# A change to a kernel

A Trainium2 kernel in raw Bass. Each change is traced through the code before it is run; then its result is given, and at the end why.

## The inputs

From the reference program:

~~~python
kernel_name = 'mk_lm_tower_d1_tok_ids512_r4_4ccd8a'
~~~

The reference program's inputs, by name, type and shape:

~~~text
x: int32 [8, 1024]
L0_tok_emb_2: float32 [25000, 128]
L0_tok_emb_3: float32 [25000, 128]
L0_tok_emb_4: float32 [25000, 128]
L0_tok_proj_w: float32 [128, 384]
L0_tok_proj_b: float32 [128]
L0_attn_w_k: float32 [128, 128]
L0_attn_w_v: float32 [128, 128]
L0_attn_w_q: float32 [128, 128]
L0_attn_W0: float32 [128, 256]
L0_attn_W1: float32 [256, 128]
L0_ffn_Wr: float32 [128, 8]
L0_ffn_br: float32 [8]
L0_ffn_W1: float32 [8, 128, 512]
L0_ffn_W2: float32 [8, 128, 512]
L0_ffn_W3: float32 [8, 512, 128]
~~~

## The kernel

This version passes the check below. Parts that the changes do not touch are left out, as marked.

~~~python
import math
from contextlib import ExitStack
import concourse.bass as bass
from concourse import mybir
P = 128
BATCH, SEQ = 8, 1024
TOK = BATCH * SEQ
D = 128
H = 256
F = 512
E = 8
NGRAM = 3
VOCAB = 25000
CHUNK = 64
NCHUNK = SEQ // CHUNK
NT = TOK // P
GT = 4
GTOK = GT * P
NG = TOK // GTOK
GPS = SEQ // GTOK
NS = NT + E - 1
ROW = 132
RSTD, NMR, SCORE = 128, 129, 130
RING = 8
WPARTS = 8
WCOLS = 2 * E * F // WPARTS
PART = 8
LAG = 6
ALPHA, LR, DECAY = 0.1, 0.01, 0.9
EPS = 1e-5
TINY = 2.0 ** -60
GRAD = -LR * 2.0 / (BATCH * CHUNK * D)
MAGIC = float(0x5F3759DF)
SKIP = float(1 << 20)
BIG = 3.0e38
def wait(eng, sem, value):
    if isinstance(value, int) and value <= 0:
        return
    eng.wait_ge(sem, value)
def tower(nc, x, emb2, emb3, emb4, proj_w, proj_b, w_k, w_v, w_q, W0, W1, Wr, br, F1, F2, F3, out):
    f32, bf16, i32 = mybir.dt.float32, mybir.dt.bfloat16, mybir.dt.int32
    f32r = mybir.dt.float32r
    ALU, ACT, AX = mybir.AluOpType, mybir.ActivationFunctionType, mybir.AxisListType.X
    tables = [emb2, emb3, emb4]
    ctx = ExitStack()
    with ctx:
        def sb(name, shape, dt=f32):
            return ctx.enter_context(nc.sbuf_tensor(name, shape, dt))
        def sem(name):
            return ctx.enter_context(nc.semaphore(name))
        colf = sb("colf", [P, P])
        colb = sb("colb", [P, P], bf16)
        rowf = sb("rowf", [P, 1])
        ident = sb("ident", [P, P])
        before = sb("before", [P, P], bf16)
        ones_bf = sb("ones_bf", [P, P], bf16)
        decay = sb("decay", [P, GPS, GT])
        lastp = sb("lastp", [P, 1])
        tiny_c = sb("tiny_c", [P, 1])
        rowp1 = sb("rowp1", [P, 1])
# ... lines 61 to 76 left out
        with nc.sbuf_tensor("xnF_all", [P, TOK], f32) as xnF_all, nc.sbuf_tensor("up_w", [P, 2 * E * F], f32) as up_w:
# ... lines 78 to 84 left out
        logits = sb("logits", [P, NT, E])
        work = sb("work", [P, 16384])
        at = [0]
        def carve(cols, dt=f32):
            a = at[0]
            at[0] += cols
            assert at[0] <= 16384, at[0]
            v = work[:, a:a + cols]
            return v if dt is f32 else v.bitcast(dt)
# ... lines 94 to 109 left out
        nmr = sb("nmr", [P, 2 * GT])
        at[0] = 0
        x2t = [carve(GTOK).rearrange("p (t d) -> p t d", t=GT) for _ in range(2)]
        route_at = at[0]
        act2 = [carve(2 * GTOK) for _ in range(2)]
        x2f = [carve(GTOK) for _ in range(2)]
        at[0] = route_at
        fE = NT * E
        big3 = lambda v: v.rearrange("p (j e) -> p j e", e=E)
        iota_e = big3(carve(fE))
        eqm, cand, lg2 = big3(carve(fE)), big3(carve(fE)), big3(carve(fE))
        oh0, oh1, ohm = (big3(carve(fE // 2, bf16)) for _ in range(3))
        incl, base = big3(carve(fE)), big3(carve(fE))
        m1, m2, t0, t1, imax, ex, den, s0, s1, pos = (carve(NT) for _ in range(10))
        slot_a, slot_b = carve(NT), carve(NT)
        pos_i, a_i, b_i = (carve(NT, i32) for _ in range(3))
        ones_f = carve(NT)
        full0, full1, k0, k1, kk, cx = carve(E), carve(E), carve(1), carve(1), carve(E), carve(1)
        nt_f, nt_i, nt_c, first = carve(E), carve(E, i32), carve(E), carve(E)
        starts = carve(NS * E).rearrange("p (a e) -> p a e", e=E)
        tile_e = carve(NS)
        NSP = NS + 1
        oh_b = carve(NT * P // 2, bf16).rearrange("p (j b) -> p j b", b=P)
        val_a = carve(NT * NSP, bf16).rearrange("p (j v a) -> p j v a", v=2, a=NSP)
        slot_v = sb("slot_v", [P, NSP])
        val0 = sb("val0", [P, NSP])
        slot_idx = sb("slot_idx", [P, NSP, 2], i32)
        slot_if = slot_idx[:].rearrange("p a v -> p (a v)")
        exp_idx = sb("exp_idx", [P, NSP], i32)
        at[0] = 0
# ... lines 140 to 148 left out
        HW = P + 3
        at[0] = 0
# ... lines 151 to 153 left out
        pz = ctx.enter_context(nc.psum_tensor("pz", [P, 1024], f32))
        pa = ctx.enter_context(nc.psum_tensor("pa", [P, 1024], f32))
        pe_ = [ctx.enter_context(nc.psum_tensor(f"pe{k}", [P, 512], f32)) for k in range(2)]
        ph = ctx.enter_context(nc.psum_tensor("ph", [P, 512], f32))
        pg = ctx.enter_context(nc.psum_tensor("pg", [P, 512], f32))
        rows_d = nc.dram_tensor("rows_d", (TOK, ROW), f32).ap()
        s_x, s_w, s_f, s_row = sem("x_loaded"), sem("weights_loaded"), sem("experts_loaded"), sem("rows_stored")
        s_const, s_pool0, s_hz = sem("constants_made"), sem("iotas_made"), sem("x_zeroed")
# ... lines 162 to 179 left out
        s_pair = sem("pair_scales_made")
        s_bn2, s_ag2, s_nw2, s_xn2 = sem("stats2_made"), sem("stats2_joined"), sem("newton2_step"), sem("normed2")
        s_x2T, s_x2F, s_lg, s_lgs = (sem(n) for n in ("normed2_transposed", "normed2_copied", "logits_in_psum", "logits_copied"))
        s_rt, s_top, s_rtact, s_cnt, s_rank, s_ohm, s_rows = (sem(n) for n in (
            "route_step", "top_two_found", "score_exp", "choices_counted", "ranks_in_psum", "choice_ready", "rows_ready"))
        s_onehot, s_slots, s_table = sem("one_hots_made"), sem("slots_in_psum"), sem("slot_table_made")
        s_is = sem("slot_indices_copied")
        s_got = [sem(f"rows_gathered{k}") for k in range(RING)]
# ... lines 188 to 193 left out
        def alone(eng, sem, value):
            if not isinstance(value, int):
                value = eng.to_reg(value)
            eng.wait_ge(s_const, 1)
            eng.wait_ge(sem, value)
        NSTEP = 12
        block = ctx.enter_context(nc.Block())
        def in_pairs(eng, body, lag=0):
            for i in range(1 + lag):
                body(i, i == 0, False)
            with eng.Fori(1 + lag, NG // 2 - 1) as i:
                body(i, False, False)
            body(NG // 2 - 1, False, True)
        def in_rings(eng, body):
            n = (NS + RING - 1) // RING
            body(0, True, False)
            with eng.Fori(1, n - 1) as i:
                body(i, False, False)
            body(n - 1, False, True)
        @block.sync
        def _(sp):
# ... lines 215 to 217 left out
            sp.dma_start(xw[1:NT, 0:2], xt[0:NT - 1, P - 2:P]).then_inc(s_x, 16)
            sp.dma_start(xw[0:NT - 1, 2 + P:3 + P], xt[1:NT, 0:1], allow_slow_non_contiguous=True).then_inc(s_x, 16)
            for dst, src in ((proj_s[:], proj_w), (wk_s[:], w_k), (wv_s[:], w_v), (wq_s[:], w_q), (w0_s[:], W0),
                             (w1_s[:], W1.rearrange("(c p) d -> p c d", p=P)), (wr_s[:], Wr),
# ... lines 222 to 226 left out
            sp.dma_start(f3_s[:], F3.rearrange("e (c p) d -> p e c d", p=P)).then_inc(s_f, 16)
            def keep(i, first, last):
                for par in range(2):
                    g = 2 * i + par
                    sp.wait_ge(s_xF, g + 1)
                    sp.dma_start(xnF_all[:, bass.ds(g * GTOK, GTOK)], xnF[par]).then_inc(s_xall[par], 16)
            in_pairs(sp, keep)
            sp.wait_ge(s_rows, 1)
            sp.dma_start(rows_d.rearrange("(j p) c -> p j c", p=P), rows[:]).then_inc(s_row, 16)
        @block.gpsimd
        def _(pool):
            nc.gpsimd.memset(xw[:], 0).then_inc(s_hz, 1)
            nc.gpsimd.iota(colf[:], pattern=[[1, P]], base=0, channel_multiplier=0,
                           allow_small_or_imprecise_dtypes=True).then_inc(s_pool0, 1)
            nc.gpsimd.iota(rowf[:], pattern=[[0, 1]], base=0, channel_multiplier=1,
                           allow_small_or_imprecise_dtypes=True).then_inc(s_pool0, 1)
            pool.wait_ge(s_idx, 1)
            def gathers(i, first, last):
                for par in range(2):
                    g = 2 * i + par
                    for n in range(NGRAM):
                        wait(pool, s_eT[n], g - 1)
                    nc.gpsimd.tensor_copy(idx_g[par][:], idx_all[:, :, bass.ds(g * GT, GT)]).then_inc(s_icopy[par], 1)
                    alone(pool, s_icopy[par], i + 1)
                    for n in range(NGRAM):
# ... lines 252 to 254 left out
                                in_offset=bass.IndirectOffsetOnAxis(ap=idx_g[par][:, n, t:t + 1], axis=0),
                            ).then_inc(s_gath[par][n], 16)
            in_pairs(pool, gathers)
            pool.wait_ge(s_lgs, NG)
            nc.gpsimd.iota(iota_e, pattern=[[0, NT], [1, E]], base=0, channel_multiplier=0,
                           allow_small_or_imprecise_dtypes=True).then_inc(s_pool0, 1)
            nc.gpsimd.iota(starts, pattern=[[1, NS], [0, E]], base=0, channel_multiplier=0,
                           allow_small_or_imprecise_dtypes=True).then_inc(s_pool0, 1)
            for c in range(WPARTS):
                C = slice(c * WCOLS, (c + 1) * WCOLS)
                pool.wait_ge(s_wh, c + 1)
                nc.gpsimd.tensor_tensor(up_l[:, C], up_w[:, C], up_h[:, C].bitcast(f32), ALU.subtract).then_inc(s_wl, 1)
            pool.wait_ge(s_table, 1)
            pool.wait_ge(s_row, 16)
            def gather(a, k, i):
                if not (isinstance(a, int) and a < RING):
                    pool.wait_ge(s_put[k % 2], 16 * ((a - RING) // 2 + 1) if isinstance(a, int)
                                 else 16 * (i * (RING // 2) + (k - RING) // 2 + 1))
                nc.gpsimd.tensor_copy(idx_s[k][:], slot_if[:, bass.ds(2 * a, 2)]).then_inc(s_is, 1)
                alone(pool, s_is, a + 1)
                nc.gpsimd.indirect_dma_start(
                    out=got[k][:], out_offset=None, in_=rows_d,
                    in_offset=bass.IndirectOffsetOnAxis(ap=idx_s[k][:, 0:1], axis=0)).then_inc(s_got[k], 16)
            def scatter(a, k):
                alone(pool, s_o, a + 1)
                nc.gpsimd.indirect_dma_start(
                    out=out.rearrange("b s d -> (b s) d"), in_=outs[k % 2],
                    out_offset=bass.IndirectOffsetOnAxis(ap=idx_s[k][:, 1:2], axis=0), in_offset=None,
                    bounds_check=TOK - 1, oob_is_err=False).then_inc(s_put[k % 2], 16)
            def move(i, first, last):
                for k in range(RING):
                    a = RING * i + k
                    if not (last and a >= NS):
                        gather(a, k, i)
                    if not (first and k < LAG):
                        scatter(a - LAG, (k - LAG) % RING)
# ... lines 291 to 294 left out
            for par in range(2):
                pool.wait_ge(s_put[par], 16 * ((NS - par + 1) // 2))
        @block.scalar
        def _(act):
            act.wait_ge(s_w, 16 * 9)
            nc.scalar.mul(nwv[:], wv_s[:], -1.0).then_inc(s_wTs, 1)
            act.wait_ge(s_wT, 1)
            nc.scalar.copy(projT[:], pz[:, 0:NGRAM * D].rearrange("p (n d) -> p n d", n=NGRAM)).then_inc(s_wTs, 1)
            nc.scalar.copy(wkT[:], pa[:, 0:D]).then_inc(s_wTs, 1)
            nc.scalar.copy(wqT[:], pa[:, D:2 * D]).then_inc(s_wTs, 1)
            nc.scalar.copy(w1T[:], pa[:, 2 * D:2 * D + H]).then_inc(s_wTs, 1)
            act.wait_ge(s_wkz, 1)
            nc.scalar.copy(wkz[:], ph[:, 0:H]).then_inc(s_wkzs, 1)
            def emb_copy(g, par, n):
                lo = (0 if par else 1 if n < 2 else 2)
                hi = GTOK - (1 if par and n > 0 else 0)
                act.wait_ge(s_eT[n], g + 1)
                wait(act, s_h0, g - 1)
                nc.scalar.copy(embF[par][:, n, lo:hi], pe_[(NGRAM * par + n) % 2][:, lo:hi]).then_inc(s_eF[n], 1)
            def normed_copy(g, par, i):
                act.wait_ge(s_xT, g + 1)
                wait(act, s_m, 2 * (g - 1))
                wait(act, s_xall[par], 16 * i)
                nc.scalar.copy(xnF[par], ph[:]).then_inc(s_xF, 1)
# ... lines 319 to 347 left out
            def memory(i, first, last):
                slot(2 * i, 0, i, first, True, not last)
                slot(2 * i + 1, 1, i, False, not last, not last)
            in_pairs(act, memory)
            pq = [pz, pa]
            def queries_gelu(g, par):
                act.wait_ge(s_q, g + 1)
                wait(act, s_h1, g - 1)
                nc.scalar.activation(act2[par], pq[par][:], ACT.Gelu).then_inc(s_a2, 1)
            def norm2(g, par, pairs):
                alone(act, s_pair, pairs)
                wait(act, s_x2T, g - 1)
                for t in range(GT):
                    c = par * GT + t
                    ins = nc.scalar.activation(x2t[par][:, t, :], rowsf[:, bass.ds((g * GT + t) * ROW, D)],
                                               ACT.Identity, bias=nmr[:, c:c + 1], scale=rstd[:, c:c + 1])
                ins.then_inc(s_xn2, 1)
            def x2_copy(g, par):
                act.wait_ge(s_x2T, g + 1)
                wait(act, s_lg, g - 1)
                nc.scalar.copy(x2f[par], pe_[par][:]).then_inc(s_x2F, 1)
            queries_gelu(0, 0)
            def recall(i, first, last):
                queries_gelu(2 * i + 1, 1)
                if not (isinstance(i, int) and i < 2):
                    x2_copy(2 * i - 3, 1)
                if not first:
                    norm2(2 * i - 2, 0, i)
                    norm2(2 * i - 1, 1, i)
                if not last:
                    queries_gelu(2 * i + 2, 0)
                if not first:
                    x2_copy(2 * i - 2, 0)
# ... lines 381 to 387 left out
            for c in range(WPARTS):
                C = slice(c * WCOLS, (c + 1) * WCOLS)
                nc.scalar.copy(up_h[:, C], up_w[:, C]).then_inc(s_wh, 1)
            act.wait_ge(s_top, 1)
            nc.scalar.activation(ex, den, ACT.Exp).then_inc(s_rtact, 1)
            act.wait_ge(s_table, 1)
            def norm_rows(a, k, turn):
                act.wait_ge(s_got[k], 16 * (turn + 1))
                wait(act, s_xgT, a - 1)
                nc.scalar.activation(xg[k % 2], got[k][:, 0:D], ACT.Identity, bias=got[k][:, NMR:NMR + 1],
                                     scale=got[k][:, RSTD:RSTD + 1]).then_inc(s_xg, 1)
            norm_rows(0, 0, 0)
            norm_rows(1, 1, 0)
            def experts(i, first, last):
                for k in range(RING):
                    a = RING * i + k
# ... lines 404 to 408 left out
                    wait(act, s_hid, a - 1)
                    nc.scalar.copy(u1s[k % 2], (pz, pa)[k % 2][:, 0:F]).then_inc(s_u1, 1)
                    act.wait_ge(s_hid, a + 1)
                    wait(act, s_eaT, a - 1)
# ... lines 413 to 415 left out
        def _(dve):
            v = nc.vector
            steps = {}
            def link(ins, s):
                steps[s] = steps.get(s, 0) + 1
                ins.then_inc(s, 1)
                dve.wait_ge(s, steps[s])
            dve.wait_ge(s_pool0, 2)
            v.tensor_scalar(ident[:], colf[:], rowf[:], None, ALU.is_equal)
            v.tensor_scalar(before[:], colf[:], rowf[:], None, ALU.is_gt)
            v.tensor_scalar(lastp[:], rowf[:], float(P - 1), None, ALU.is_equal)
            v.memset(ones_bf[:], 1.0)
            v.tensor_copy(colb[:], colf[:])
# ... lines 429 to 442 left out
            def mod(dst, src, done=s_hstep):
                link(v.tensor_scalar(qi, src, 1.0 / VOCAB, None, ALU.mult), s_hstep)
                link(v.scalar_tensor_tensor(rr, qi, -float(VOCAB), src, ALU.mult, ALU.add), s_hstep)
                link(v.tensor_scalar(tt, rr, 0.0, float(VOCAB), ALU.is_lt, ALU.mult), s_hstep)
                link(v.tensor_tensor(rr, rr, tt, ALU.add), s_hstep)
                link(v.tensor_scalar(tt, rr, float(VOCAB), -float(VOCAB), ALU.is_ge, ALU.mult), s_hstep)
                link(v.tensor_tensor(dst, rr, tt, ALU.add), done)
# ... lines 450 to 459 left out
            v.tensor_copy(idx_all[:], pg[:, 0:NGRAM * NT].rearrange("p (n j) -> p n j", n=NGRAM)).then_inc(s_idx, 1)
            def newton(var, n, g, s, between=None):
                k = [0]
                ve_, se, ya_, yb_, r_ = (t[:, 0:n] for t in (ve, seed, ya, yb, rstd))
                def step(ins):
                    k[0] += 1
                    ins.then_inc(s, 1)
                    dve.wait_ge(s, g * NSTEP + k[0])
# ... lines 468 to 477 left out
            def bn(g, s_in, s_a, s_b, at_=0):
                alone(dve, s_in, g + 1)
                for t in range(GT):
                    ins = v.bn_stats(stats[:, t, :], rowsf[:, bass.ds((g * GT + t) * ROW, D)])
                ins.then_inc(s_a, 1)
                alone(dve, s_a, g + 1)
                for t in range(GT):
                    ins = v.bn_aggr(mv[:, at_ + t, :], stats[:, t, :])
                ins.then_inc(s_b, 1)
                dve.wait_ge(s_b, g + 1)
            def emb_copy(g, par):
                lo, hi = (1, GTOK) if par == 0 else (0, GTOK - 1)
                dve.wait_ge(s_eT[1], g + 1)
                wait(dve, s_h0, g - 1)
                v.tensor_copy(embF[par][:, 1, lo:hi], pe_[(NGRAM * par + 1) % 2][:, lo:hi]).then_inc(s_eF[1], 1)
            def h0_rows(g):
                dve.wait_ge(s_h0, g + 1)
                v.tensor_tensor(rows[:, bass.ds(g * GT, GT), 0:D], ph[:].rearrange("p (t d) -> p t d", t=GT),
                                bias_bc[:].unsqueeze(1).to_broadcast([P, GT, D]), ALU.add).then_inc(s_h0s, 1)
                bn(g, s_h0s, s_bn, s_ag)
            def norm(g, par):
                wait(dve, s_g0, g - 1)
                for t in range(GT):
                    ins = v.tensor_scalar(xnT[par][:, t, :], rowsf[:, bass.ds((g * GT + t) * ROW, D)],
                                          mv[:, t, 0:1], rstd[:, t:t + 1], ALU.subtract, ALU.mult)
                ins.then_inc(s_xn, 1)
# ... lines 504 to 510 left out
            def residual(g, par, h):
                dve.wait_ge(s_m, 2 * g + h + 1)
                v.tensor_tensor(res_t[:, h * H:(h + 1) * H].rearrange("p (t d) -> p t d", t=2),
                                pa[:, h * GTOK:h * GTOK + H].rearrange("p (t d) -> p t d", t=2),
                                decay[:, par, 2 * h:2 * h + 2].unsqueeze(2).to_broadcast([P, 2, D]), ALU.mult).then_inc(s_res, 1)
            def slot(g, par, is_first, has1, has2):
# ... lines 517 to 532 left out
                wait(dve, s_da, g)
                v.tensor_copy(halves(res_f[:]), halves(pa[:])[:, :, H:2 * H]).then_inc(s_rF, 1)
                dve.wait_ge(s_n1, g + 1)
                dve.wait_ge(s_r, g + 1)
# ... lines 537 to 544 left out
                wait(dve, s_g0, g)
                v.tensor_tensor(dz, num, pa[:], ALU.mult).then_inc(s_dz, 1)
            def memory(i, first, last):
                slot(2 * i, 0, first, True, not last)
                slot(2 * i + 1, 1, False, not last, not last)
            in_pairs(dve, memory)
            dve.wait_ge(s_g0, NG)
            dve.wait_ge(s_g1, NG)
            v.tensor_copy(g0raw[:], pg[:, 0:H]).then_inc(s_ups, 1)
            v.tensor_copy(g1T[:], pg[:, H:2 * H]).then_inc(s_ups, 1)
# ... lines 555 to 560 left out
            v.tensor_copy(wqz[:], pe_[1][:, 0:H]).then_inc(s_ups, 1)
            def logits_copy(g):
                dve.wait_ge(s_lg, g + 1)
                v.tensor_tensor(logits[:, bass.ds(g * GT, GT), :], pg[:, 0:GT * E].rearrange("p (t e) -> p t e", t=GT),
                                br_bc[:].unsqueeze(1).to_broadcast([P, GT, E]), ALU.add).then_inc(s_lgs, 1)
            def recall(i, first, last):
                for par in range(2):
                    g = 2 * i + par
# ... lines 569 to 580 left out
                        dve.wait_ge(s_pair, i + 1)
                        v.tensor_copy(rows[:, pair, NMR:NMR + 1], nmr[:].unsqueeze(2))
            in_pairs(dve, recall, 2)
            for g in range(NG - 4, NG):
                logits_copy(g)
            def b3(a):
                return a.unsqueeze(2).to_broadcast([P, NT, E])
            def red(dst, src, op):
                return v.tensor_reduce(dst, src, AX, op)
            rt = lambda ins: link(ins, s_rt)
            dve.wait_ge(s_lgs, NG)
            dve.wait_ge(s_pool0, 4)
            rt(red(m1, logits[:], ALU.max))
            lg = logits[:]
            for m, t, oh, nxt in ((m1, t0, oh0, lg2), (m2, t1, oh1, None)):
                rt(v.tensor_tensor(eqm, lg, b3(m), ALU.is_equal))
                rt(v.scalar_tensor_tensor(cand, eqm, -float(E), iota_e, ALU.mult, ALU.add))
                rt(red(t, cand, ALU.min))
                rt(v.tensor_tensor(oh, cand, b3(t), ALU.is_equal))
                if nxt is not None:
                    rt(v.scalar_tensor_tensor(nxt, oh, -BIG, lg, ALU.mult, ALU.add))
                    rt(red(m2, nxt, ALU.max))
                    lg = nxt
            link(v.tensor_tensor(den, m2, m1, ALU.subtract), s_top)
            dve.wait_ge(s_rtact, 1)
            rt(v.tensor_scalar(den, ex, 1.0, None, ALU.add))
            rt(v.reciprocal(s0, den))
            rt(v.tensor_tensor(s1, ex, s0, ALU.mult))
            dve.wait_ge(s_cnt, 1)
            rt(v.tensor_reduce(full0, pz[:, 0:fE].rearrange("p (j e) -> p e j", e=E), AX, ALU.add))
            rt(v.tensor_reduce(full1, pz[:, 512:512 + fE].rearrange("p (j e) -> p e j", e=E), AX, ALU.add))
            for full, oh, k in ((full0, oh0, k0), (full1, oh1, k1)):
                rt(v.tensor_scalar(full, full, float(TOK), None, ALU.is_ge))
                rt(v.tensor_tensor(kk, full, oh[:, NT - 1, :], ALU.mult))
                rt(v.tensor_reduce(k, kk, AX, ALU.add))
                rt(v.tensor_tensor(k, k, lastp[:], ALU.mult))
            rt(v.tensor_scalar(imax, t0, float(E), None, ALU.add))
            rt(v.tensor_scalar(pos, t1, float(E), None, ALU.add))
            L = slice(NT - 1, NT)
            for idx, k in ((imax, k0), (pos, k1)):
                rt(v.tensor_scalar(kk[:, 0:1], k, -1.0, 1.0, ALU.mult, ALU.add))
                rt(v.tensor_tensor(idx[:, L], idx[:, L], kk[:, 0:1], ALU.mult))
            rt(v.tensor_tensor(imax, imax, pos, ALU.max))
            link(v.tensor_tensor(ohm, iota_e, b3(imax), ALU.is_equal), s_ohm)
            rt(v.tensor_tensor(kk[:, 0:1], s0[:, L], k0, ALU.mult))
            rt(v.tensor_tensor(kk[:, 1:2], s1[:, L], k1, ALU.mult))
            rt(v.tensor_tensor(cx, kk[:, 0:1], kk[:, 1:2], ALU.add))
            rt(v.tensor_tensor(pos, s0, s1, ALU.add))
            rt(v.tensor_tensor(s0[:, L], s0[:, L], kk[:, 0:1], ALU.subtract))
            rt(v.tensor_tensor(s1[:, L], s1[:, L], kk[:, 1:2], ALU.subtract))
            rt(v.tensor_tensor(pos[:, L], s0[:, L], s1[:, L], ALU.add))
            rt(v.tensor_copy(rows[:, :, SCORE], pos))
            lr = rows[:, NT - 1, :]
            rt(v.scalar_tensor_tensor(lr[:, 0:D], x2t[1][:, GT - 1, :], cx, lr[:, 0:D], ALU.mult, ALU.add))
            rt(v.tensor_scalar(kk[:, 0:1], lr[:, RSTD:RSTD + 1], cx, 1.0, ALU.mult, ALU.add))
            rt(v.reciprocal(kk[:, 1:2], kk[:, 0:1]))
            link(v.tensor_scalar(lr[:, RSTD:NMR + 1], lr[:, RSTD:NMR + 1], kk[:, 1:2], None, ALU.mult), s_rows)
            rt(v.memset(ones_f, 1.0))
            dve.wait_ge(s_rank, 1)
            tot = pa[:, 512:512 + fE].rearrange("p (j e) -> p j e", e=E)
            for e in range(E):
# ... lines 642 to 646 left out
            rt(v.tensor_tensor_scan(nt_c, ones_f[:, 0:E], nt_f, 0.0, ALU.mult, ALU.add))
            rt(v.tensor_tensor(first, nt_c, nt_f, ALU.subtract))
            rt(v.tensor_scalar(nt_f, first, float(P), None, ALU.mult))
            rt(v.tensor_tensor(base, incl, tot, ALU.subtract))
            rt(v.tensor_tensor(base, base, pa[:, 0:fE].rearrange("p (j e) -> p j e", e=E), ALU.add))
            rt(v.tensor_tensor(base, base, nt_f.unsqueeze(1).to_broadcast([P, NT, E]), ALU.add))
            rt(v.tensor_tensor(base, base, ohm, ALU.mult))
            rt(red(pos, base, ALU.add))
            rt(v.tensor_copy(pos_i, pos))
            rt(v.tensor_scalar(a_i, pos_i, 7, None, ALU.arith_shift_right))
            rt(v.tensor_scalar(b_i, pos_i, P - 1, None, ALU.bitwise_and))
            rt(v.tensor_copy(slot_a, a_i))
            rt(v.tensor_copy(slot_b, b_i))
            for j in range(NT):
                v.tensor_scalar(oh_b[:, j, :], colb[:], slot_b[:, j:j + 1], None, ALU.is_equal)
                v.tensor_scalar(val_a[:, j, 0, :], colb[:, 0:NSP], slot_a[:, j:j + 1], float(j), ALU.is_equal, ALU.mult)
                ins = v.tensor_scalar(val_a[:, j, 1, :], colb[:, 0:NSP], slot_a[:, j:j + 1], rowp1[:], ALU.is_equal, ALU.mult)
                if (j + 1) % PART == 0:
                    ins.then_inc(s_onehot, 1)
            rt(v.tensor_tensor(starts, starts, first.unsqueeze(1).to_broadcast([P, NS, E]), ALU.is_ge))
            rt(v.tensor_reduce(tile_e, starts, AX, ALU.add))
            rt(v.tensor_scalar(exp_idx[:, 0:NS], tile_e, -1.0, None, ALU.add))
            dve.wait_ge(s_slots, 1)
# ... lines 670 to 674 left out
            def in_copy(a, k):
                dve.wait_ge(s_xgT, a + 1)
                wait(dve, s_u, 2 * a - 2)
                v.tensor_copy(xg_h[k % 2][:], ph[:, 0:P]).then_inc(s_xgH, 1)
                dve.wait_ge(s_xgH, a + 1)
                v.tensor_tensor(xg_l[k % 2][:], ph[:, 0:P], xg_h[k % 2][:].bitcast(f32), ALU.subtract).then_inc(s_xgF, 1)
            def gelu_copy(a, k):
                dve.wait_ge(s_eaT, a + 1)
                wait(dve, s_y, a - 1)
                v.tensor_copy(act_eF[k % 2], pe_[0][:]).then_inc(s_eaF, 1)
            def out_rows(a, k, i):
                dve.wait_ge(s_y, a + 1)
                if isinstance(a, int):
                    wait(dve, s_put[k % 2], 16 * ((a - 2) // 2 + 1))
                else:
                    dve.wait_ge(s_put[k % 2], 16 * (i * (RING // 2) + (k - 2) // 2 + 1))
                r = got[k % RING]
                v.scalar_tensor_tensor(outs[k % 2], pe_[1][:, 0:D], r[:, SCORE:SCORE + 1], r[:, 0:D],
                                       ALU.mult, ALU.add).then_inc(s_o, 1)
            in_copy(0, 0)
            in_copy(1, 1)
            def experts(i, first_, last_):
                for k in range(RING):
                    a = RING * i + k
                    if not (last_ and a >= NS):
                        dve.wait_ge(s_u, 2 * a + 2)
                        dve.wait_ge(s_u1, a + 1)
                        wait(dve, s_ea, a - 1)
                        v.tensor_tensor(hid[k % 2], u1s[k % 2], (pz, pa)[k % 2][:, F:2 * F], ALU.mult).then_inc(s_hid, 1)
                    if not (first_ and k < 1) and not (last_ and a - 1 >= NS):
                        gelu_copy(a - 1, k - 1)
# ... lines 706 to 714 left out
        def _(pe):
# ... lines 716 to 722 left out
            tr(pa[:, 2 * D:3 * D], w1_s[:, 0, :], ident[:])
            tr(pa[:, 3 * D:4 * D], w1_s[:, 1, :], ident[:]).then_inc(s_wT, 1)
            pe.wait_ge(s_hash, 1)
            tr(pg[:, 0:NT], h2[:, 2:2 + P], ident[0:NT, 0:NT])
# ... lines 727 to 732 left out
            def emb_T(g, par, i, which=range(NGRAM)):
                for n in which:
                    pe.wait_ge(s_gath[par][n], 16 * GT * (i + 1))
                    wait(pe, s_eF[(n + 1) % NGRAM], g if n < 2 else g + 1)
                    for t in range(GT):
                        ins = tr(pe_[(NGRAM * par + n) % 2][:, t * P:(t + 1) * P], gath[par][:, n, t, :], ident[:])
                    ins.then_inc(s_eT[n], 1)
            def h0_mm(g, par):
                for n in range(NGRAM):
                    pe.wait_ge(s_eF[n], g + 1)
                wait(pe, s_xF, g)
                for t in range(GT):
                    for n in range(NGRAM):
                        ins = mm(ph[:, t * P:(t + 1) * P], embF[par][:, n, t * P:(t + 1) * P], projT[:, n, :],
                                 start=(n == 0), stop=(n == NGRAM - 1))
                ins.then_inc(s_h0, 1)
            def xn_T(g, par):
                pe.wait_ge(s_xn, g + 1)
                for t in range(GT):
                    ins = tr(ph[:, t * P:(t + 1) * P], xnT[par][:, t, :], ident[:])
                ins.then_inc(s_xT, 1)
            def grad0(g, par, start):
                pe.wait_ge(s_dz, g + 1)
                for t in range(GT):
                    ins = mm(pg[:, 0:H], xnT[par][:, t, :], dz[:, t * H:(t + 1) * H],
                             start=False, stop=False, skip_group_check=True)
                ins.then_inc(s_g0, 1)
# ... lines 760 to 762 left out
            def slot(g, par, i, is_first, has1, has2):
# ... lines 764 to 781 left out
                for h in range(2):
                    for t in (2 * h, 2 * h + 1):
                        T = slice(t * P, (t + 1) * P)
# ... lines 785 to 810 left out
            def memory(i, first, last):
                slot(2 * i, 0, i, first, True, not last)
                slot(2 * i + 1, 1, i, False, not last, not last)
# ... lines 814 to 819 left out
            pe.wait_ge(s_ups, 3)
            mm(pe_[1][:, 0:H], wqT[:], fw0[:], start=True, stop=True).then_inc(s_up, 1)
            pe.wait_ge(s_ups, 5)
            for par in range(2):
                pe.wait_ge(s_xall[par], 16 * (NG // 2))
            pq = [pz, pa]
            def query(g, par):
                wait(pe, s_a2, g - 1)
                for c in range(2):
                    ins = mm(pq[par][:, c * GTOK:(c + 1) * GTOK], wqz[:, c * P:(c + 1) * P],
                             xnF_all[:, bass.ds(g * GTOK, GTOK)], start=True, stop=True)
                ins.then_inc(s_q, 1)
            def x2_T(g, par):
                pe.wait_ge(s_xn2, g + 1)
                wait(pe, s_x2F, g)
                for t in range(GT):
                    ins = tr(pe_[par][:, t * P:(t + 1) * P], x2t[par][:, t, :], ident[:])
                ins.then_inc(s_x2T, 1)
            def logit_mm(g, par):
                pe.wait_ge(s_x2F, g + 1)
                wait(pe, s_lgs, g)
                for t in range(GT):
                    ins = mm(pg[:, t * E:(t + 1) * E], x2f[par][:, t * P:(t + 1) * P], wr_s[:], start=True, stop=True)
                ins.then_inc(s_lg, 1)
            def h1_mm(g, par):
                pe.wait_ge(s_a2, g + 1)
                wait(pe, s_h1s, g)
                for t in range(GT):
                    for c in range(2):
                        ins = mm(ph[:, t * P:(t + 1) * P], act2[par][:, c * GTOK + t * P:c * GTOK + (t + 1) * P],
                                 fw1[:, c, :], start=(c == 0), stop=(c == 1))
                ins.then_inc(s_h1, 1)
            query(0, 0)
            def recall(i, first, last):
                behind = not (isinstance(i, int) and i < 2)
                query(2 * i + 1, 1)
# ... lines 856 to 871 left out
            x2_T(NG - 1, 1)
            logit_mm(NG - 2, 0)
            logit_mm(NG - 1, 1)
            pe.wait_ge(s_top, 1)
            mm(pz[:, 0:fE], ones_bf[:], oh0, start=True, stop=True)
            mm(pz[:, 512:512 + fE], ones_bf[:], oh0, start=True, stop=False)
            mm(pz[:, 512:512 + fE], ones_bf[:], oh1, start=False, stop=True).then_inc(s_cnt, 1)
            pe.wait_ge(s_ohm, 1)
            mm(pa[:, 0:fE], before[:], ohm, start=True, stop=True)
            mm(pa[:, 512:512 + fE], ones_bf[:], ohm, start=True, stop=True).then_inc(s_rank, 1)
            for j in range(NT):
                if j % PART == 0:
                    pe.wait_ge(s_onehot, j // PART + 1)
                ins = mm(pe_[0][:, 0:2 * NSP], oh_b[:, j, :], val_a[:, j, :, :].rearrange("p v a -> p (v a)"),
                         start=(j == 0), stop=(j == NT - 1))
# ... lines 887 to 889 left out
            def in_T(a, k):
                pe.wait_ge(s_xg, a + 1)
                wait(pe, s_xgF, a)
                tr(ph[:, 0:P], xg[k % 2], ident[:]).then_inc(s_xgT, 1)
            def expert_of(a):
                return pe.value_load(exp_idx[0:1, bass.ds(a, 1)], min_val=0, max_val=E - 1)
            def down(a, k, e):
                pe.wait_ge(s_eaF, a + 1)
                wait(pe, s_o, a)
                for c in range(4):
                    ins = mm(pe_[1][:, 0:D], act_eF[k % 2][:, c * P:(c + 1) * P], f3_f[:, bass.ds(e * F + c * D, D)],
                             start=(c == 0), stop=(c == 3))
                ins.then_inc(s_y, 1)
            def gelu_T(a, k):
                pe.wait_ge(s_ea, a + 1)
                wait(pe, s_eaF, a)
                for c in range(4):
                    ins = tr(pe_[0][:, c * P:(c + 1) * P], act_e[k % 2][:, c * P:(c + 1) * P], ident[:])
                ins.then_inc(s_eaT, 1)
            in_T(0, 0)
            in_T(1, 1)
            def experts(i, first, last):
                e = {0: expert_of(RING * i)}
                for k in range(RING):
                    a = RING * i + k
                    if not (last and a >= NS):
# ... lines 916 to 919 left out
                        for h in range(2):
                            W = bass.ds(e[k] * F + h * E * F, F)
                            to = pu[:, h * F:(h + 1) * F]
                            mm(to, x_h, up_h[:, W], start=True, stop=False)
                            mm(to, x_h, up_l[:, W], start=False, stop=False)
                            mm(to, x_l, up_h[:, W], start=False, stop=True).then_inc(s_u, 1)
                    if k + 1 < RING and not (last and a + 1 >= NS):
                        e[k + 1] = expert_of(a + 1)
# ... lines 928 to 939 left out
_INS = ['x', 'L0_tok_emb_2', 'L0_tok_emb_3', 'L0_tok_emb_4', 'L0_tok_proj_w', 'L0_tok_proj_b', 'L0_attn_w_k',
        'L0_attn_w_v', 'L0_attn_w_q', 'L0_attn_W0', 'L0_attn_W1', 'L0_ffn_Wr', 'L0_ffn_br', 'L0_ffn_W1',
        'L0_ffn_W2', 'L0_ffn_W3']
_OUTS = [((BATCH, SEQ, D), 'float32')]
def kernel(**inputs):
# ... lines 945 to 950 left out
    for name in _INS:
        a = _np.ascontiguousarray(inputs[name])
        arrays[f"in_{name}_dram"] = a
        args.append(nc.dram_tensor(f"in_{name}_dram", a.shape, _mybir.dt.from_np(a.dtype), kind="ExternalInput").ap())
    for i, (shape, dtype) in enumerate(_OUTS):
        dt = _mybir.dt.from_np(_np.dtype(dtype))
        args.append(nc.dram_tensor(f"out_{i}_dram", shape, dt, kind="ExternalOutput").ap())
# ... lines 958 to 961 left out
~~~

## The check

Each version is built for the chip and then run in the instruction-level simulator with its race detector on. The run must end, and the outputs must be finite and agree with the reference within bounds. A version can fail by a data race, a semaphore race, a deadlock, NaN or inf, wrong values, a read of memory that it has not written, or a refusal by the build. The simulator fills memory that was never written with NaN and refuses most reads of bytes that still belong to an earlier tile. The race detector takes semaphore waits and drains, with what follows from them, as order. Queue order serves between TensorE's matmuls and transposes, except in the row-tile case below; on another engine it does not order a compute instruction's write after an earlier compute instruction's read, whatever the distance. It also counts as data races, when nothing orders them, two engines on one PSUM bank and 32-partition quadrant, reads included; two matmuls from different row tiles of one tiling mode into one bank and quadrant; and two Pool instructions in which different Q7 cores both read or both write the same 16 partitions, the cores being counted from each operand's start partition. A wait on an engine's compute instruction covers its earlier compute instructions. Most reads of SBUF or PSUM bytes last written under another tensor's name are refused, padding included.

## Change 1, to the kernel above

~~~diff
--- before.py
+++ after.py
@@ -24,7 +24,7 @@
 RING = 8
 WPARTS = 8
 WCOLS = 2 * E * F // WPARTS
-PART = 8
+PART = 16
 LAG = 6
 ALPHA, LR, DECAY = 0.1, 0.01, 0.9
 EPS = 1e-5
@@ -53,6 +53,7 @@
         rowf = sb("rowf", [P, 1])
         ident = sb("ident", [P, P])
         before = sb("before", [P, P], bf16)
+        iota_m = sb("iota_m", [P, E])
         ones_bf = sb("ones_bf", [P, P], bf16)
         decay = sb("decay", [P, GPS, GT])
         lastp = sb("lastp", [P, 1])
@@ -116,21 +117,27 @@
         at[0] = route_at
         fE = NT * E
         big3 = lambda v: v.rearrange("p (j e) -> p j e", e=E)
-        iota_e = big3(carve(fE))
+        oh_a_at = at[0]
         eqm, cand, lg2 = big3(carve(fE)), big3(carve(fE)), big3(carve(fE))
-        oh0, oh1, ohm = (big3(carve(fE // 2, bf16)) for _ in range(3))
+        oh01 = carve(fE, bf16).rearrange("p (j v e) -> p j v e", v=2, e=E)
+        ohm = big3(carve(fE // 2, bf16))
         incl, base = big3(carve(fE)), big3(carve(fE))
-        m1, m2, t0, t1, imax, ex, den, s0, s1, pos = (carve(NT) for _ in range(10))
-        slot_a, slot_b = carve(NT), carve(NT)
+        m1, m2, imax, ex, den, s0, s1, pos = (carve(NT) for _ in range(8))
+        t01 = carve(2 * NT).rearrange("p (j v) -> p j v", v=2)
+        slot_a, slot_b, tile_b = (carve(NT // 2, bf16) for _ in range(3))
         pos_i, a_i, b_i = (carve(NT, i32) for _ in range(3))
         ones_f = carve(NT)
-        full0, full1, k0, k1, kk, cx = carve(E), carve(E), carve(1), carve(1), carve(E), carve(1)
+        cnt_a, cnt_b, full, kk = (carve(2 * E) for _ in range(4))
+        cnt = carve(E, bf16)
+        drop, stay, both, cx, sc = carve(2), carve(2), carve(2), carve(1), carve(2)
         nt_f, nt_i, nt_c, first = carve(E), carve(E, i32), carve(E), carve(E)
         starts = carve(NS * E).rearrange("p (a e) -> p a e", e=E)
         tile_e = carve(NS)
         NSP = NS + 1
         oh_b = carve(NT * P // 2, bf16).rearrange("p (j b) -> p j b", b=P)
         val_a = carve(NT * NSP, bf16).rearrange("p (j v a) -> p j v a", v=2, a=NSP)
+        oh_a = work[:, oh_a_at:oh_a_at + NT * NSP // 2].bitcast(bf16).rearrange("p (j a) -> p j a", a=NSP)
+        assert NT * NSP // 2 <= 5 * fE
         slot_v = sb("slot_v", [P, NSP])
         val0 = sb("val0", [P, NSP])
         slot_idx = sb("slot_idx", [P, NSP, 2], i32)
@@ -180,8 +187,8 @@
         s_pair = sem("pair_scales_made")
         s_bn2, s_ag2, s_nw2, s_xn2 = sem("stats2_made"), sem("stats2_joined"), sem("newton2_step"), sem("normed2")
         s_x2T, s_x2F, s_lg, s_lgs = (sem(n) for n in ("normed2_transposed", "normed2_copied", "logits_in_psum", "logits_copied"))
-        s_rt, s_top, s_rtact, s_cnt, s_rank, s_ohm, s_rows = (sem(n) for n in (
-            "route_step", "top_two_found", "score_exp", "choices_counted", "ranks_in_psum", "choice_ready", "rows_ready"))
+        s_rt, s_cready, s_top, s_rtact, s_cnt, s_rank, s_ohm, s_rows = (sem(n) for n in (
+            "route_step", "choices_summed", "top_two_found", "score_exp", "choices_counted", "ranks_in_psum", "choice_ready", "rows_ready"))
         s_onehot, s_slots, s_table = sem("one_hots_made"), sem("slots_in_psum"), sem("slot_table_made")
         s_is = sem("slot_indices_copied")
         s_got = [sem(f"rows_gathered{k}") for k in range(RING)]
@@ -255,11 +262,6 @@
                                 in_offset=bass.IndirectOffsetOnAxis(ap=idx_g[par][:, n, t:t + 1], axis=0),
                             ).then_inc(s_gath[par][n], 16)
             in_pairs(pool, gathers)
-            pool.wait_ge(s_lgs, NG)
-            nc.gpsimd.iota(iota_e, pattern=[[0, NT], [1, E]], base=0, channel_multiplier=0,
-                           allow_small_or_imprecise_dtypes=True).then_inc(s_pool0, 1)
-            nc.gpsimd.iota(starts, pattern=[[1, NS], [0, E]], base=0, channel_multiplier=0,
-                           allow_small_or_imprecise_dtypes=True).then_inc(s_pool0, 1)
             for c in range(WPARTS):
                 C = slice(c * WCOLS, (c + 1) * WCOLS)
                 pool.wait_ge(s_wh, c + 1)
@@ -422,7 +424,8 @@
                 dve.wait_ge(s, steps[s])
             dve.wait_ge(s_pool0, 2)
             v.tensor_scalar(ident[:], colf[:], rowf[:], None, ALU.is_equal)
-            v.tensor_scalar(before[:], colf[:], rowf[:], None, ALU.is_gt)
+            v.tensor_scalar(before[:], colf[:], rowf[:], -1.0, ALU.is_gt, ALU.add)
+            v.tensor_scalar(iota_m[:], colf[:, 0:E], -float(E), None, ALU.add)
             v.tensor_scalar(lastp[:], rowf[:], float(P - 1), None, ALU.is_equal)
             v.memset(ones_bf[:], 1.0)
             v.tensor_copy(colb[:], colf[:])
@@ -581,61 +584,67 @@
                         dve.wait_ge(s_pair, i + 1)
                         v.tensor_copy(rows[:, pair, NMR:NMR + 1], nmr[:].unsqueeze(2))
             in_pairs(dve, recall, 2)
-            for g in range(NG - 4, NG):
-                logits_copy(g)
-            def b3(a):
-                return a.unsqueeze(2).to_broadcast([P, NT, E])
+            rt = lambda ins: link(ins, s_rt)
             def red(dst, src, op):
                 return v.tensor_reduce(dst, src, AX, op)
-            rt = lambda ins: link(ins, s_rt)
+            def top_two(J, counts):
+                n = J.stop - J.start
+                b3 = lambda a: a.unsqueeze(2).to_broadcast([P, n, E])
+                iota = iota_m[:].unsqueeze(1).to_broadcast([P, n, E])
+                lg = logits[:, J, :]
+                for c, m in ((0, m1), (1, m2)):
+                    t, oh = t01[:, J, c], oh01[:, J, c, :]
+                    rt(red(m[:, J], lg, ALU.max))
+                    rt(v.tensor_tensor(eqm[:, J, :], lg, b3(m[:, J]), ALU.is_equal))
+                    rt(v.tensor_tensor(cand[:, J, :], eqm[:, J, :], iota, ALU.mult))
+                    rt(red(t, cand[:, J, :], ALU.min))
+                    rt(v.tensor_tensor(oh, cand[:, J, :], b3(t), ALU.is_equal))
+                    if c == 0:
+                        rt(v.scalar_tensor_tensor(lg2[:, J, :], oh, -BIG, lg, ALU.mult, ALU.add))
+                        lg = lg2[:, J, :]
+                rt(red(counts, oh01[:, J, :, :].rearrange("p j v e -> p (v e) j"), ALU.add))
+            logits_copy(NG - 4)
+            logits_copy(NG - 3)
+            early = (NG - 2) * GT
+            top_two(slice(0, early), cnt_a)
+            rt(v.memset(ones_f, 1.0))
+            rt(v.tensor_copy(tile_b, colf[:, 0:NT]))
+            logits_copy(NG - 2)
+            logits_copy(NG - 1)
             dve.wait_ge(s_lgs, NG)
-            dve.wait_ge(s_pool0, 4)
-            rt(red(m1, logits[:], ALU.max))
-            lg = logits[:]
-            for m, t, oh, nxt in ((m1, t0, oh0, lg2), (m2, t1, oh1, None)):
-                rt(v.tensor_tensor(eqm, lg, b3(m), ALU.is_equal))
-                rt(v.scalar_tensor_tensor(cand, eqm, -float(E), iota_e, ALU.mult, ALU.add))
-                rt(red(t, cand, ALU.min))
-                rt(v.tensor_tensor(oh, cand, b3(t), ALU.is_equal))
-                if nxt is not None:
-                    rt(v.scalar_tensor_tensor(nxt, oh, -BIG, lg, ALU.mult, ALU.add))
-                    rt(red(m2, nxt, ALU.max))
-                    lg = nxt
+            top_two(slice(early, NT), cnt_b)
+            link(v.tensor_tensor(cnt, cnt_a, cnt_b, ALU.add), s_cready)
             link(v.tensor_tensor(den, m2, m1, ALU.subtract), s_top)
+            rt(v.tensor_tensor(imax, t01[:, :, 0], t01[:, :, 1], ALU.max))
+            L = slice(NT - 1, NT)
+            dve.wait_ge(s_cnt, 1)
+            rt(v.tensor_scalar(full, pz[:, 0:2 * E], float(TOK), None, ALU.is_ge))
+            rt(v.tensor_tensor(kk, full, oh01[:, NT - 1, :, :].rearrange("p v e -> p (v e)"), ALU.mult))
+            rt(red(drop, kk.rearrange("p (v e) -> p v e", v=2), ALU.add))
+            rt(v.tensor_scalar(drop, drop, lastp[:], None, ALU.mult))
+            rt(v.tensor_scalar(stay, drop, -1.0, 1.0, ALU.mult, ALU.add))
+            rt(v.scalar_tensor_tensor(both, t01[:, NT - 1, :], float(E), stay, ALU.add, ALU.mult))
+            rt(v.tensor_tensor(imax[:, L], both[:, 0:1], both[:, 1:2], ALU.max))
+            rt(v.tensor_scalar(imax[:, L], imax[:, L], -float(E), None, ALU.add))
+            link(v.tensor_tensor(ohm, iota_m[:].unsqueeze(1).to_broadcast([P, NT, E]),
+                                 imax.unsqueeze(2).to_broadcast([P, NT, E]), ALU.is_equal), s_ohm)
             dve.wait_ge(s_rtact, 1)
             rt(v.tensor_scalar(den, ex, 1.0, None, ALU.add))
             rt(v.reciprocal(s0, den))
             rt(v.tensor_tensor(s1, ex, s0, ALU.mult))
-            dve.wait_ge(s_cnt, 1)
-            rt(v.tensor_reduce(full0, pz[:, 0:fE].rearrange("p (j e) -> p e j", e=E), AX, ALU.add))
-            rt(v.tensor_reduce(full1, pz[:, 512:512 + fE].rearrange("p (j e) -> p e j", e=E), AX, ALU.add))
-            for full, oh, k in ((full0, oh0, k0), (full1, oh1, k1)):
-                rt(v.tensor_scalar(full, full, float(TOK), None, ALU.is_ge))
-                rt(v.tensor_tensor(kk, full, oh[:, NT - 1, :], ALU.mult))
-                rt(v.tensor_reduce(k, kk, AX, ALU.add))
-                rt(v.tensor_tensor(k, k, lastp[:], ALU.mult))
-            rt(v.tensor_scalar(imax, t0, float(E), None, ALU.add))
-            rt(v.tensor_scalar(pos, t1, float(E), None, ALU.add))
-            L = slice(NT - 1, NT)
-            for idx, k in ((imax, k0), (pos, k1)):
-                rt(v.tensor_scalar(kk[:, 0:1], k, -1.0, 1.0, ALU.mult, ALU.add))
-                rt(v.tensor_tensor(idx[:, L], idx[:, L], kk[:, 0:1], ALU.mult))
-            rt(v.tensor_tensor(imax, imax, pos, ALU.max))
-            link(v.tensor_tensor(ohm, iota_e, b3(imax), ALU.is_equal), s_ohm)
-            rt(v.tensor_tensor(kk[:, 0:1], s0[:, L], k0, ALU.mult))
-            rt(v.tensor_tensor(kk[:, 1:2], s1[:, L], k1, ALU.mult))
-            rt(v.tensor_tensor(cx, kk[:, 0:1], kk[:, 1:2], ALU.add))
             rt(v.tensor_tensor(pos, s0, s1, ALU.add))
-            rt(v.tensor_tensor(s0[:, L], s0[:, L], kk[:, 0:1], ALU.subtract))
-            rt(v.tensor_tensor(s1[:, L], s1[:, L], kk[:, 1:2], ALU.subtract))
-            rt(v.tensor_tensor(pos[:, L], s0[:, L], s1[:, L], ALU.add))
+            rt(v.tensor_copy(sc[:, 0:1], s0[:, L]))
+            rt(v.tensor_copy(sc[:, 1:2], s1[:, L]))
+            rt(v.tensor_tensor(both, sc, drop, ALU.mult))
+            rt(v.tensor_tensor(cx, both[:, 0:1], both[:, 1:2], ALU.add))
+            rt(v.tensor_tensor(sc, sc, stay, ALU.mult))
+            rt(v.tensor_tensor(pos[:, L], sc[:, 0:1], sc[:, 1:2], ALU.add))
             rt(v.tensor_copy(rows[:, :, SCORE], pos))
             lr = rows[:, NT - 1, :]
             rt(v.scalar_tensor_tensor(lr[:, 0:D], x2t[1][:, GT - 1, :], cx, lr[:, 0:D], ALU.mult, ALU.add))
             rt(v.tensor_scalar(kk[:, 0:1], lr[:, RSTD:RSTD + 1], cx, 1.0, ALU.mult, ALU.add))
             rt(v.reciprocal(kk[:, 1:2], kk[:, 0:1]))
             link(v.tensor_scalar(lr[:, RSTD:NMR + 1], lr[:, RSTD:NMR + 1], kk[:, 1:2], None, ALU.mult), s_rows)
-            rt(v.memset(ones_f, 1.0))
             dve.wait_ge(s_rank, 1)
             tot = pa[:, 512:512 + fE].rearrange("p (j e) -> p j e", e=E)
             for e in range(E):
@@ -647,8 +656,7 @@
             rt(v.tensor_tensor_scan(nt_c, ones_f[:, 0:E], nt_f, 0.0, ALU.mult, ALU.add))
             rt(v.tensor_tensor(first, nt_c, nt_f, ALU.subtract))
             rt(v.tensor_scalar(nt_f, first, float(P), None, ALU.mult))
-            rt(v.tensor_tensor(base, incl, tot, ALU.subtract))
-            rt(v.tensor_tensor(base, base, pa[:, 0:fE].rearrange("p (j e) -> p j e", e=E), ALU.add))
+            rt(v.tensor_tensor(base, incl, pa[:, 0:fE].rearrange("p (j e) -> p j e", e=E), ALU.add))
             rt(v.tensor_tensor(base, base, nt_f.unsqueeze(1).to_broadcast([P, NT, E]), ALU.add))
             rt(v.tensor_tensor(base, base, ohm, ALU.mult))
             rt(red(pos, base, ALU.add))
@@ -657,13 +665,16 @@
             rt(v.tensor_scalar(b_i, pos_i, P - 1, None, ALU.bitwise_and))
             rt(v.tensor_copy(slot_a, a_i))
             rt(v.tensor_copy(slot_b, b_i))
-            for j in range(NT):
-                v.tensor_scalar(oh_b[:, j, :], colb[:], slot_b[:, j:j + 1], None, ALU.is_equal)
-                v.tensor_scalar(val_a[:, j, 0, :], colb[:, 0:NSP], slot_a[:, j:j + 1], float(j), ALU.is_equal, ALU.mult)
-                ins = v.tensor_scalar(val_a[:, j, 1, :], colb[:, 0:NSP], slot_a[:, j:j + 1], rowp1[:], ALU.is_equal, ALU.mult)
-                if (j + 1) % PART == 0:
-                    ins.then_inc(s_onehot, 1)
-            rt(v.tensor_tensor(starts, starts, first.unsqueeze(1).to_broadcast([P, NS, E]), ALU.is_ge))
+            wb = colb[:].unsqueeze(1)
+            for q in range(NT // PART):
+                J = slice(q * PART, (q + 1) * PART)
+                across = lambda a, n: a[:, J].unsqueeze(2).to_broadcast([P, PART, n])
+                rt(v.tensor_tensor(oh_a[:, J, :], wb[:, :, 0:NSP].to_broadcast([P, PART, NSP]), across(slot_a, NSP), ALU.is_equal))
+                v.tensor_tensor(oh_b[:, J, :], wb.to_broadcast([P, PART, P]), across(slot_b, P), ALU.is_equal)
+                v.tensor_tensor(val_a[:, J, 0, :], oh_a[:, J, :], across(tile_b, NSP), ALU.mult)
+                v.tensor_scalar(val_a[:, J, 1, :], oh_a[:, J, :], rowp1[:], None, ALU.mult).then_inc(s_onehot, 1)
+            rt(v.tensor_tensor(starts, colf[:, 0:NS].unsqueeze(2).to_broadcast([P, NS, E]),
+                               first.unsqueeze(1).to_broadcast([P, NS, E]), ALU.is_ge))
             rt(v.tensor_reduce(tile_e, starts, AX, ALU.add))
             rt(v.tensor_scalar(exp_idx[:, 0:NS], tile_e, -1.0, None, ALU.add))
             dve.wait_ge(s_slots, 1)
@@ -872,13 +883,13 @@
             x2_T(NG - 1, 1)
             logit_mm(NG - 2, 0)
             logit_mm(NG - 1, 1)
-            pe.wait_ge(s_top, 1)
-            mm(pz[:, 0:fE], ones_bf[:], oh0, start=True, stop=True)
-            mm(pz[:, 512:512 + fE], ones_bf[:], oh0, start=True, stop=False)
-            mm(pz[:, 512:512 + fE], ones_bf[:], oh1, start=False, stop=True).then_inc(s_cnt, 1)
+            pe.wait_ge(s_cready, 1)
+            mm(pz[:, 0:E], ones_bf[:], cnt[:, 0:E], start=True, stop=True)
+            mm(pz[:, E:2 * E], ones_bf[:], cnt[:, 0:E], start=True, stop=False)
+            mm(pz[:, E:2 * E], ones_bf[:], cnt[:, E:2 * E], start=False, stop=True).then_inc(s_cnt, 1)
             pe.wait_ge(s_ohm, 1)
-            mm(pa[:, 0:fE], before[:], ohm, start=True, stop=True)
-            mm(pa[:, 512:512 + fE], ones_bf[:], ohm, start=True, stop=True).then_inc(s_rank, 1)
+            mm(pa[:, 512:512 + fE], ones_bf[:], ohm, start=True, stop=True)
+            mm(pa[:, 0:fE], before[:], ohm, start=True, stop=True).then_inc(s_rank, 1)
             for j in range(NT):
                 if j % PART == 0:
                     pe.wait_ge(s_onehot, j // PART + 1)
~~~

### Trace

1. Hunks in order.
 - `PART` 8 to 16: `s_onehot` now counts to 64/16 = 4.
 - New SBUF tensor `iota_m` [P, 8].
 - `work` is re-carved. `iota_e` goes, `oh0`/`oh1` become `oh01`, `t0`/`t1` become `t01`, `slot_a`/`slot_b`/`tile_b` are bf16, and `oh_a` is an alias at `oh_a_at`.
 - New semaphore `s_cready`.
 - Pool loses `pool.wait_ge(s_lgs, NG)` and two iotas; `s_pool0` now ends at 2.
 - `before` becomes (col > row) - 1; `iota_m` = col - 8.
 - Routing on Vector is split into `top_two(0:56)` and `top_two(56:64)`. The `s_lgs` wait sits between them; counts go through `cnt`, and `ones_f` is made earlier.
 - `base` loses the subtraction of `tot`.
 - One-hots are built 16 tiles at a time, both `val_a` halves from `oh_a`; `starts` is made on Vector.
 - TensorE waits for `s_cready`, writes `pz[:, 0:16]`, and swaps its two `pa` matmuls.

2. The carve, in columns. `x2t` is 0..1024, so `route_at` = 1024. The older view has `act2[0]` 1024..2048, `act2[1]` 2048..3072, `x2f[0]` 3072..3584, `x2f[1]` 3584..4096. The new view has `eqm` 1024, `cand` 1536, `lg2` 2048, `oh01` 2560..3072, `ohm` 3072..3328, `incl` 3328..3840, `base` 3840..4352, the eight NT vectors 4352..4864, `t01` 4864..4992, the bf16 trio to 5088, the integer trio to 5280, `ones_f` to 5344, the four count vectors to 5408, `cnt` to 5416. `oh01` in bf16 holds 1024 elements = 64*2*8, so the shape fits.

3. Does the early `top_two` write bytes still in use by recall? It writes 1024..3072 plus items above 4352, so `x2f` is untouched while groups 14 and 15 are still being projected. What remains is `act2`, read by `h1_mm`. The last `h1_mm` feeds `ph`, which Vector must consume to form the rows of group 15 inside `recall`; that wait lies in partly left-out lines, so it is not guessed at. `ohm` and `incl` overlay `x2f`, but are first written after `dve.wait_ge(s_lgs, NG)`, and each `logits_copy(g)` waits for `s_lg`. That part is closed.

4. Which logits exist for `top_two(slice(0, early), cnt_a)`? `early` = (16 - 2)*4 = 56. Group 12 covers tiles 48..51 and group 13 covers 52..55, so the copies of `NG - 4` and `NG - 3` complete the range by value. Order is a separate matter. The lines run:
 `logits_copy(NG - 3)`: `dve.wait_ge(s_lg, g + 1)` with g + 1 = 14, then `v.tensor_tensor(logits[:, bass.ds(g * GT, GT), :], ...).then_inc(s_lgs, 1)`, which brings `s_lgs` to 14.
 `top_two`: `rt(red(m[:, J], lg, ALU.max))` with `lg = logits[:, J, :]`, J = 0:56.
 Between the write of tiles 52..55 and this reduce there is no wait on `s_lgs`. `rt` increments `s_rt` and waits only after the reduce has been issued.

5. Could a wait reach the copy of group 13 indirectly? The last wait before the reduce is `s_lg` >= 14, raised by `logit_mm(13)`. That matmul follows `wait(pe, s_lgs, g)` with g = 13, which proves copies 0..12 only. The TensorE wait for `s_lgs` >= 14 belongs to `logit_mm(14)`, and Vector sees its result first in `logits_copy(NG - 2)`, issued after the whole early pass. `early = ...` and the lambdas are Python and emit nothing. No drain is printed. So the write and the read on Vector are adjacent with nothing but queue order.

6. Does queue order serve on Vector? The Trainium skill's page "VectorE: DVE Perf Modes" says the pipeline flush does not make a same-engine read after write safe: with no semaphore between two consecutive operations, stale tails were measured. The check counts waits and drains as order, and exempts TensorE only. Before the change `dve.wait_ge(s_lgs, NG)` stood before the first reduce; it now stands before the second `top_two` only. The suspicion stands: a data race on `logits[:, 52:56, :]`.

7. Removed Pool wait. Pool next does `pool.wait_ge(s_wh, c + 1)`. The scalar copies that raise `s_wh` follow `queries_gelu(15, 1)`, which waits `s_q` >= 16, so reads of `xnF_all` are done wherever `up_h` may lie. The placement of `up_l` is in left-out lines. No remaining wait asks `s_pool0` for more than 2, so nothing hangs there.

8. Selection arithmetic. `eqm * iota_m` gives e - 8 at a maximum and 0 elsewhere, so the minimum is the lowest matching index minus 8. The one-hot compares `cand` with it: correct. For the last tile, `both` = (t + 8)*stay, the maximum, then -8: the same index space as `iota_m`, matching the old rule. Counts per partition are at most 64 and exact in bf16; the first-choice sum plus the second-choice sum reaches `pz[:, 8:16]` by accumulation. The `start=True` at `pz[:, E:2 * E]` clears bits in the bank, not the finished data in `pz[:, 0:8]`.

9. Rank arithmetic. With `before` = strict - 1, the matmul gives rank - tot, so `incl + pa` equals the old `incl - tot + rank`. The matmul pair raises `s_rank` on its second instruction, and TensorE finishes in order, so both are covered.

10. One-hots. `oh_a` spans 64*72/2 = 2304 columns, 1024..3328, covering `eqm` through `ohm`. `ohm` is last read by TensorE before `s_rank` and by Vector in the linked `base * ohm`, so both reads are ordered. Each group first links `oh_a`, then writes `oh_b` and both `val_a` halves, with `s_onehot` on the last; a wait on it covers the earlier ones. q = 0 gives 1, q = 3 gives 4; TensorE at j = 48 waits for 48//16 + 1 = 4. Slot numbers up to 71 and positions up to 127 are exact in bf16. `starts` reads the constant `colf` and writes its own bytes.

11. `s_cready` is raised by `link` once, from 0 to 1, matching `pe.wait_ge(s_cready, 1)`. `s_top` still reaches 1 for the scalar `Exp`, and `s_rtact` returns 1 before `den` is rewritten.

12. Weighing. The values, spaces, semaphore totals and operands look sound. The one unordered pair is the copy of group 13 into `logits` and the first early reduce; it is present on every schedule and comes before any later routing step. The forecast is that the race detector reports it.

Verdict before the run: it fails with a data race (chance of passing: 10 in 100).

### Result

The version failed with a data race.

~~~text
RaceCondition: Single-core race (core 0)
READ(logits) without proper synchronization with prior op WRITE(logits) which is DVE instruction #889, but this READ is only synchronized with DVE instructions through #888.
Prior Instruction I-2560 : DVE TensorTensor wait:S[logits_in_psum]>=14 out=[dt.float32@logits_set+416:[[512, 128], [1, 32]]] in=[dt.float32@pg_set:[[512, 128], [1, 32]], dt.float32@br_bc_set:[[8, 128], [0, 4], [1, 8]]] op=AluOpType.add  update:S[logits_copied]++1
Current Instruction I-2561 : DVE TensorReduce out=[dt.float32@work_set+4352:[[16384, 128], [1, 56]]] in=[dt.float32@logits_set:[[512, 128], [8, 56], [1, 8]]] op=AluOpType.max axis=AxisListType.X  update:S[route_step]++1
~~~

## Trying a fix

Steps 4 to 6 found this. The WRITE, DVE instruction #889 (I-2560), is `logits_copy(NG - 3)`, with its offset 416 = 52*8; I-2561 is the first early `red`, over 56 tiles, ordered only through #888. The repair must wait for `s_lgs` at 14, `NG - 2`.

~~~diff
--- before.py
+++ after.py
@@ -607,4 +607,5 @@
             logits_copy(NG - 3)
             early = (NG - 2) * GT
+            dve.wait_ge(s_lgs, NG - 2)
             top_two(slice(0, early), cnt_a)
             rt(v.memset(ones_f, 1.0))
~~~

Copies 0 to 13 each raise `s_lgs` once, so 14 is reached before the reduce without help from any later Vector instruction, and no deadlock arises. The wait covers tiles 0..55; the second pass keeps its wait for `NG`. The remaining risk is a second fault that this one hid: the early writes over `act2`, whose last reader is likely awaited in left-out lines of `recall`, or the re-carved routing. Passing is likely. Chance of passing: 87 in 100.

The patched version passed the check.

The run confirms that a wait for 14 copies before the early reduce is enough for the check; the patched version was not run on a chip. The patch cures the fault and adds no more order than needed: it waits only for copies that the reduce reads. The early pass stays ahead of the copies of groups 14 and 15, and nothing of the change is given up. The forecast's word on the last `act2` reader was a guess at left-out lines, marked as likely.

## Why change 1 failed

The deciding rule is the check's: on Vector only waits, drains and what follows from them order a read after a write. Before the change `dve.wait_ge(s_lgs, NG)` stood ahead of the first reduce and covered all the copies.

The Trainium skill's page "VectorE: DVE Perf Modes" calls this pattern unsafe and measured stale tails. Here 416 elements per partition are read before the 32 exposed ones, so actual staleness on a chip is unclear; it was not run.

The trace in hindsight. Steps 4 to 6 decided it and hold, and the message names the pair that they found. The reduce's output offset, 4352, also agrees with `m1` as carved in step 2. Step 3 left the end of the `act2` reads, and step 7 the placement of `up_l`, to left-out lines. The failing run showed only that the `logits` pair was met first; the patched version keeps the early pass and passes, which settles those doubts for the check.

To carry over. When a whole-buffer pass is split so that part of it runs before the wait that guarded the buffer, check that each write whose bytes the moved part reads is still ordered before that read by a wait, a drain or what follows from them, even when both are on one engine other than TensorE.
